# A change to a kernel

A Trainium2 kernel in raw Bass. Each change is traced through the code before it is run; then its result is given, and at the end why.

## The inputs

From the reference program:

~~~python
kernel_name = 'mk_seq_preln_d2_jaxref_r4_b30a8e'
~~~

The reference program's inputs, by name, type and shape:

~~~text
L0_attn_X: float32 [8, 512, 256]
L0_attn_W_Q: float32 [256, 256]
L0_attn_W_K: float32 [256, 256]
L0_attn_W_V: float32 [256, 256]
L0_ffn_Wr: float32 [8, 256]
L0_ffn_br: float32 [8]
L0_ffn_W1: float32 [8, 1024, 256]
L0_ffn_b1: float32 [8, 1024]
L0_ffn_W2: float32 [8, 256, 1024]
L0_ffn_b2: float32 [8, 256]
L1_attn_Wqkv: float32 [768, 256]
L1_attn_Wo: float32 [256, 256]
L1_ffn_wqkv: float32 [2, 256, 1536]
L1_ffn_q_scale: float32 [2, 64]
L1_ffn_k_scale: float32 [2, 64]
L1_ffn_wo: float32 [2, 512, 256]
L1_ffn_ln_g: float32 [2, 256]
L1_ffn_ln_b: float32 [2, 256]
L1_ffn_w1: float32 [2, 256, 1364]
L1_ffn_b1: float32 [2, 1364]
L1_ffn_w2: float32 [2, 682, 256]
L1_ffn_b2: float32 [2, 256]
~~~

## The kernel

This version passes the check below. Parts that the changes do not touch are left out, as marked.

~~~python
from contextlib import ExitStack
import numpy as np
import concourse.bass as bass
from concourse import mybir
F32 = mybir.dt.float32
F32R = mybir.dt.float32r
BF16 = mybir.dt.bfloat16
I32 = mybir.dt.int32
U32 = mybir.dt.uint32
ALU = mybir.AluOpType
ACT = mybir.ActivationFunctionType
AX = mybir.AxisListType.X
P = 128
B, L, D = 8, 512, 256
NT = L // P
DC = D // P
NS = 2
# ... lines 18 to 40 left out
        last = chain.mark(dve.bn_stats(stats[:, t, 6 * i:6 * i + 6], src))
    return last
def row_stats(dve, chain, var_ready, parts, stats, mv, ve, done=0):
    for t in range(done, NT):
        last = tile_stats(dve, chain, parts, stats, t)
# ... lines 46 to 48 left out
        last = chain.mark(dve.bn_aggr(mv[:, t, :], stats[:, t, 0:6 * n]))
    chain.wait(last)
    dve.tensor_scalar(ve[:, :], mv[:, :, 1], EPS, None, ALU.add).then_inc(var_ready, 1)
# ... lines 52 to 56 left out
def phase_attn0(nc, g):
    with ExitStack() as ctx:
        def sb(name, shape, dt=F32):
            return ctx.enter_context(nc.sbuf_tensor(f"a_{name}", shape, dt))
        def stream(name, shape, dt=F32):
# ... lines 62 to 78 left out
        qT, kT = stream("qT", [P, DC, L]), stream("kT", [P, DC, L])
        x2T = qT
# ... lines 81 to 86 left out
        nmax, rsum, rinv = stream("nmax", [P, NT]), stream("rsum", [P, NT]), stream("rinv", [P, NT])
# ... lines 88 to 97 left out
        scores_ready, nmax_ready, probs_ready = sem2("scores_ready"), sem2("nmax_ready"), sem2("probs_ready")
# ... lines 99 to 106 left out
        with nc.Block() as block:
# ... lines 108 to 130 left out
            def _(dve):
# ... lines 132 to 146 left out
                for pair in range(PAIRS):
# ... lines 148 to 156 left out
                    def row_max(s, qt):
                        dve.wait_ge(scores_ready[s], pair * NT + qt + 1)
                        dve.tensor_reduce(nmax[s][:, qt:qt + 1], bank[s][qt % 2][:], AX, ALU.max, negate=True)\
                           .then_inc(nmax_ready[s], 1)
# ... lines 161 to 166 left out
                    def residual(s, qt):
                        chain.step(dve.reciprocal(rinv[s][:, qt:qt + 1], rsum[s][:, qt:qt + 1]))
                        dve.wait_ge(o_psum[s], pair * NT + qt + 1)
                        dve.scalar_tensor_tensor(x[s][:, qt, :], bank[s][3][:, 0:D], rinv[s][:, qt:qt + 1],
                                                 x[s][:, qt, :], ALU.mult, ALU.add).then_inc(x1_ready[s], 1)
# ... lines 172 to 199 left out
                    for s in range(NS):
                        dve.wait_ge(logits_psum[s], pair + 1)
                        tile = (pair * NS + s) * NT
                        dve.tensor_tensor(g.logits[:, tile:tile + NT, :],
                                          bank[s][2][:, 0:NT * EXPERTS].rearrange("p (t e) -> p t e", e=EXPERTS),
                                          br[:].unsqueeze(1).to_broadcast([P, NT, EXPERTS]), ALU.add).then_inc(logits_read[s], 1)
            @block.gpsimd
            def _(pool):
# ... lines 208 to 218 left out
                for pair in range(PAIRS):
                    for i, dst in enumerate([qT, kT]):
                        for s in range(NS):
                            for j, op in enumerate([ALU.subtract, ALU.add]):
# ... lines 223 to 231 left out
            def _(act):
# ... lines 233 to 240 left out
                for pair in range(PAIRS):
# ... lines 242 to 246 left out
                    for qt in range(NT):
                        for s in range(NS):
                            act.wait_ge(nmax_ready[s], pair * NT + qt + 1)
                            if qt:
                                act.wait_ge(probsT_psum[s], pair * NT + qt)
                            act.activation(probs[s][:], bank[s][qt % 2][:], ACT.Exp, bias=nmax[s][:, qt:qt + 1],
# ... lines 253 to 261 left out
            def _(pe):
# ... lines 263 to 272 left out
                for pair in range(PAIRS):
# ... lines 274 to 291 left out
                    def scores(s, qt):
# ... lines 293 to 297 left out
                        for c in range(DC):
                            last = pe.matmul(bank[s][qt % 2][:], qT[s][:, c, qt * P:(qt + 1) * P], kT[s][:, c, :],
                                             start=c == 0, stop=c == DC - 1)
                        last.then_inc(scores_ready[s], 1)
# ... lines 302 to 340 left out
                    for qt in range(NT + 1):
                        for s in range(NS):
                            if qt < NT:
                                scores(s, qt)
# ... lines 345 to 380 left out
    def keep(self, name, shape, dt=F32):
        return self.ctx.enter_context(self.nc.sbuf_tensor(name, shape, dt))
def phase_route(nc, g):
    TE = TILES * EXPERTS
    with ExitStack() as ctx:
        def sb(name, shape, dt=F32):
            return ctx.enter_context(nc.sbuf_tensor(f"m_{name}", shape, dt))
# ... lines 388 to 396 left out
        rows, row = sb("rows", [P, TILES, EXPERTS]), sb("row", [P, TILES])
# ... lines 398 to 402 left out
        with nc.Block() as block:
# ... lines 404 to 419 left out
            def _(dve):
# ... lines 421 to 426 left out
                step(dve.tensor_reduce(best[:], g.logits[:], AX, ALU.max))
                step(dve.tensor_tensor(onehot[:], g.logits[:], over_experts(best[:]), ALU.is_equal))
                step(dve.tensor_scalar(order[:], iota[:, 0:EXPERTS], -1.0, float(EXPERTS), ALU.mult, ALU.add))
                step(dve.tensor_tensor(score[:], onehot[:], order[:].unsqueeze(1).to_broadcast([P, TILES, EXPERTS]), ALU.mult))
                step(dve.tensor_reduce(best[:], score[:], AX, ALU.max))
# ... lines 432 to 434 left out
                for e in range(EXPERTS):
                    last = chain.mark(dve.tensor_tensor_scan(upto[:, e, :], ones[:], totals[:, e, :], 0.0, ALU.mult, ALU.add))
# ... lines 437 to 440 left out
                step(dve.tensor_reduce(slots_of[:], passed[:], AX, ALU.add))
                step(dve.tensor_tensor_scan(ends[:], ones[:, 0:EXPERTS], slots_of[:], 0.0, ALU.mult, ALU.add))
# ... lines 443 to 446 left out
                step(dve.tensor_reduce(owner[:], over[:], AX, ALU.add))
                step(dve.tensor_scalar(g.owner[:], owner[:], float(EXPERTS - 1), None, ALU.min))
                step(dve.tensor_tensor(passed[:], upto[:], totals[:], ALU.subtract))
                step(dve.tensor_tensor(rows[:], rank_psum[:].rearrange("p (t e) -> p t e", e=EXPERTS),
                                       passed[:].rearrange("p e t -> p t e"), ALU.add))
                step(dve.tensor_tensor(rows[:], rows[:], base[:].unsqueeze(1).to_broadcast([P, TILES, EXPERTS]), ALU.add))
                step(dve.tensor_tensor(rows[:], rows[:], onehot[:], ALU.mult))
                step(dve.tensor_reduce(row[:], rows[:], AX, ALU.add))
# ... lines 455 to 464 left out
def phase_experts(nc, g):
    with ExitStack() as ctx:
        def sb(name, shape, dt=F32):
            return ctx.enter_context(nc.sbuf_tensor(f"m_{name}", shape, dt))
# ... lines 469 to 491 left out
        with nc.Block() as block:
# ... lines 493 to 508 left out
            def _(dve):
# ... lines 510 to 517 left out
                def finish(j):
# ... lines 519 to 521 left out
                    dve.tensor_tensor(y[:, j % 2, :].unsqueeze(1), y_bank[j % 2][:, 0:D].unsqueeze(1),
                                      g.b2[:, bass.ds(owner[j % 3], 1), :], ALU.add).then_inc(y_ready, 1)
# ... lines 524 to 587 left out
                    if j < SLOTS:
                        up(j)
                    if j:
                        down(j - 1)
        nc.all_engine_barrier(sems_to_clear=sem_range)
H1, DH1 = 16, 16
HG = 4
GROUPS = H1 // HG
HP = H1 // 2
def phase_attn1(nc, g):
    with ExitStack() as ctx:
        def sb(name, shape, dt=F32):
            return ctx.enter_context(nc.sbuf_tensor(f"c_{name}", shape, dt))
        def stream(name, shape, dt=F32):
            return [sb(f"{name}{s}", shape, dt) for s in range(NS)]
        sems = []
        def sem(name):
            sems.append(ctx.enter_context(nc.semaphore(f"c_{name}", num=LOOP_SEMS + len(sems))))
            return sems[-1]
        def sem2(name):
            return [sem(f"{name}{s}") for s in range(NS)]
        QK = 2 * D
        KEYS = NT * (NT + 1) // 2 * P
        w = sb("wqkv1", [P, DC, 3 * D])
        wo = stream("wo1", [P, DC, D])
        rope = sb("rope1", [P, NT, 2, 2, DH1])
        came = stream("came", [P, NT, D])
        xn = came
        rows_of = [stream("cx", [P, NT, D]), stream("yrow", [P, NT, D])]
        rowb = stream("rowb", [P, NT], I32)
        probsT = stream("cprobsT", [P, 2, 2, KEYS])
        early = [a[:].rearrange("p c i k -> p (c i k)") for a in probsT]
        xnT = [a[:, NT * D:NT * D + DC * L].rearrange("p (c l) -> p c l", l=L) for a in early]
        cosed = [a[:, NT * D + DC * L:NT * D + DC * L + QK] for a in early]
        sined = [a[:, NT * D + DC * L + QK:NT * D + DC * L + 2 * QK] for a in early]
        qhl = stream("qhl", [P, H1, 4, DH1], F32R)
        khl = stream("khl", [P, H1, 4, DH1], F32R)
        qT, kT = stream("cqT", [P, HP, L], F32R), stream("ckT", [P, HP, L], F32R)
        v = stream("cv", [P, NT, H1, 2 * DH1])
        CHUNKS = H1 // 2
        raw = sb("raw", [P, CHUNKS, L])
        y0 = [raw[:, 2 * s:2 * s + 2].rearrange("p a n -> p (a n)").rearrange("p (t n) -> p t n", n=D) for s in range(NS)]
        o, oT = sb("o", [P, NT, NS, CHUNKS, 2 * DH1]), xnT
        stats, mv = stream("cstats", [P, NT, 6]), stream("cmv", [P, NT, 2])
        ve, rstd = stream("cve", [P, NT]), stream("crstd", [P, NT])
# ... lines 633 to 638 stand in the diff
        end_bank = [bank[s][i] for s in range(NS) for i in range(2)]
        c_in, c_set = g.once("c_in"), g.once("c_set")
        y_in = [g.once(f"rows_in{s}") for s in range(NS)]
        x_stored, y_stored = ([g.once(f"{n}_stored{s}") for s in range(NS)] for n in ("x3", "y0"))
        first_in, row_first = g.once("x1_first_in"), g.once("row_first")
        x_in, row_copied, y0_ready = sem2("cx_in"), sem2("row_copied"), sem2("y0_ready")
        var2_ready, rstd2_ready = sem2("cvar2"), sem2("crstd2")
        x2_ready, dve_chain, var_ready, rstd_ready = sem2("x2_ready"), sem("c_chain"), sem2("cvar"), sem2("crstd")
        xn_ready, xnT_psum, xnT_ready = sem2("cxn_ready"), sem2("cxnT_psum"), sem2("cxnT_ready")
        qk_psum, v_psum, v_ready = sem2("cqk_psum"), sem2("cv_psum"), sem2("cv_ready")
        turned, rotated, high_ready = sem2("turned"), sem2("rotated"), sem2("high_ready")
        q_split, k_split = sem2("q_split"), sem2("k_split")
        qkT_psum, qkT_ready = sem2("qkT_psum"), sem2("qkT_ready")
        scores_ready, nmax_ready, probs_ready = sem2("cscores"), sem2("cnmax_r"), sem2("cprobs_r")
        nmax_high, nmax_split, nmaxT_psum, nmaxT_ready = sem("nmax_high"), sem("nmax_split"), sem("nmaxT_psum"), sem("nmaxT_ready")
        nmax_rows = [sem2(f"nmax_rows{i}") for i in range(2)]
        turned_scores, banned_out, pv_done, o_ready = sem2("turned_scores"), sem2("banned_out"), sem("pv_done"), sem("o_ready")
        oT_psum, oT_ready, raw_ready, raw_psum = sem2("oT_psum"), sem2("oT_ready"), sem("raw_ready"), sem("raw_psum")
        wo_psum, x3_ready = sem2("wo_psum"), sem2("x3_ready")
        sem_range = range(sems[0].num, sems[-1].num + 1)
        assert len(sem_range) == len(sems)
        turns = [(s, t) for t in range(NT) for s in range(NS)]
        LAG = 3
        def head(s, c, i):
            return 4 * (c // 2) + (c % 2 ^ s) + 2 * i
        PER_CHUNK = 6
        units = [(c, qt, i, n) for c in range(CHUNKS) for qt, i, n in ((3, 0, 1), (3, 1, 1), (2, 0, 1), (2, 1, 1), (1, 0, 2), (0, 0, 2))]
        pieces = [(c, i, kts) for c in range(CHUNKS) for kts in ((0,), (1,), (3, 2)) for i in range(2)]
        UNITS = len(units)
        assert UNITS == len(pieces) == CHUNKS * PER_CHUNK
        key_start = [sum(NT - j for j in range(kt)) * P for kt in range(NT)]
        MAX_LAG, SCORE_LAG = 3, 11
        rotation = []
        for u in range(UNITS + MAX_LAG):
            if u < UNITS:
                rotation += [("scores", u, s) for s in range(NS)]
            if u >= PER_CHUNK - 1 + MAX_LAG and (u - MAX_LAG) % PER_CHUNK == PER_CHUNK - 1:
                rotation.append(("maxima", (u - MAX_LAG) // PER_CHUNK, 0))
        def score_place(what, u, s=0):
            return score_bank[rotation.index((what, u, s)) % 4]
        def turned_place(j, s):
            return turned_bank[(NS * j + s) % 3]
        def gather(pool, s, pair):
            for t in range(NT):
                pool.indirect_dma_start(rows_of[pair % 2][s][:, t, :], None, g.ys_d,
                                        bass.IndirectOffsetOnAxis(ap=rowb[s][:, t:t + 1], axis=0)).then_inc(y_in[s], 16)
        with nc.Block() as block:
            @block.sync
            def _(sp):
                for s in range(NS):
                    sp.dma_start(came[s][:], g.x1_d[s].rearrange("(t p) n -> p t n", p=P)).then_inc(first_in, 16)
                sp.dma_start(w[:], g.Wqkv1T.rearrange("(c p) n -> p c n", p=P)).then_inc(c_in, 16)
                sp.dma_start(rope[:], g.rope1).then_inc(c_in, 16)
                for s in range(NS):
                    sp.dma_start(wo[s][:], g.Wo1T[s].rearrange("(c p) n -> p c n", p=P)).then_inc(c_in, 16)
                sp.wait_ge(first_in, 16 * NS)
                sp.wait_ge(c_in, 64)
            @block.gpsimd
            def _(pool):
                for s in range(NS):
                    pool.tensor_copy(rowb[s][:], g.row_of[:, s * NT:(s + 1) * NT]).then_inc(row_first, 1)
                pool.wait_ge(row_first, NS)
                for s in range(NS):
                    gather(pool, s, 0)
# ... lines 703 to 719 stand in the diff
                for pair in range(PAIRS):
                    for s in range(NS):
                        if pair + 1 < PAIRS:
                            sp.wait_ge(xnT_psum[s], pair * DC + DC)
                            sp.dma_start(came[s][:], g.x1_d[pair * NS + (NS + s)].rearrange("(t p) n -> p t n", p=P)).then_inc(x_in[s], 16)
                    for c in range(CHUNKS):
                        sp.wait_ge(nmaxT_ready, pair * CHUNKS + c + 1)
                        for s in range(NS):
                            for i in range(2):
                                h, row = head(s, c, i), 2 * (2 * s + i)
                                r = 64 * (h % 2) + 2 * DH1
                                sp.dma_start(qT[s][r:r + 2, h // 2, :].bitcast(F32), nmaxT[row:row + 2, c % 2, :].bitcast(F32)).then_inc(nmax_rows[c % 2][s], 16)
                    for s in range(NS):
                        sp.wait_ge(x3_ready[s], pair * NT + NT)
                        sp.dma_start(g.x3_d[pair * NS + s].rearrange("(t p) n -> p t n", p=P), rows_of[pair % 2][s][:]).then_inc(x_stored[s], 16)
                    for s in range(NS):
                        sp.wait_ge(y0_ready[s], pair * NT + NT)
                        sp.dma_start(g.y_d[0][pair * NS + s].rearrange("(t p) n -> p t n", p=P), y0[s]).then_inc(y_stored[s], 16)
            @block.gpsimd
            def _(pool):
                for pair in range(PAIRS):
                    def power_first(s, trip):
                        pool.wait_ge(var_ready[s], trip + 1)
                        pool.tensor_tensor(rstd[s][:], ve[s][:], g.minus_half[:, 0:NT], ALU.pow).then_inc(rstd_ready[s], 1)
                    def power_second(s):
                        pool.wait_ge(var2_ready[s], pair + 1)
                        pool.tensor_tensor(rstd[s][:], ve[s][:], g.minus_half[:, 0:NT], ALU.pow).then_inc(rstd2_ready[s], 1)
                    if pair == 0:
                        for s in range(NS):
                            power_first(s, 0)
                    def low_q(s, t):
                        pool.wait_ge(high_ready[s], pair * (2 * NT) + 2 * t + 1)
                        src, high = cosed[s][:, 0:D].rearrange("p (h d) -> p h d", d=DH1), qhl[s][:, :, 0, :]
                        pool.tensor_tensor(qhl[s][:, :, 1, :], src, high.bitcast(F32), ALU.subtract).then_inc(q_split[s], 1)
                    for t in range(NT):
                        for s in range(NS):
                            pool.wait_ge(turned[s], pair * (3 * NT) + 3 * (t + 1))
                            pool.tensor_tensor(cosed[s][:], cosed[s][:], sined[s][:], ALU.add).then_inc(rotated[s], 1)
                            if t or s:
                                low_q(*((s - 1, t) if s else (NS - 1, t - 1)))
                    low_q(NS - 1, NT - 1)
                    if pair + 1 < PAIRS:
                        for s in range(NS):
                            pool.wait_ge(y_in[s], (pair + 1) * (16 * NT))
                            first = (pair + 1) * (NS * NT) + s * NT
                            pool.tensor_copy(rowb[s][:], g.row_of[:, first:first + NT]).then_inc(row_copied[s], 1)
# ... lines 766 to 770 left out
                    def split_maxima(c):
                        for s in range(NS):
                            pool.wait_ge(nmax_ready[s], pair * UNITS + PER_CHUNK * (c + 1))
                        if c >= 2:
                            pool.wait_ge(nmaxT_psum, pair * CHUNKS + c - 1)
                        src = nmax[:, c % 2].rearrange("p t s i -> p t (s i)")
                        high, low = (nmax_hl[:, c % 2, :, a:2 * NS * 2:2] for a in range(2))
                        pool.tensor_copy(high, src).then_inc(nmax_high, 1)
                        pool.wait_ge(nmax_high, pair * CHUNKS + c + 1)
# ... lines 780 to 786 left out
                    for u in range(UNITS + SCORE_LAG + 1):
                        c, k = divmod(u - PER_CHUNK, PER_CHUNK)
                        if k == 0 and 0 <= c < CHUNKS:
# ... lines 790 to 800 left out
            def _(dve):
                chain = Chain(dve, dve_chain)
                for pair in range(PAIRS):
                    x = rows_of[pair % 2]
                    def first_norm(trip):
                        rows = rows_of[trip % 2]
                        for s in range(NS):
                            if trip:
                                dve.wait_ge(x_in[s], trip * 16)
                            dve.wait_ge(y_in[s], trip * (16 * NT) + 16 * NT)
                            dve.tensor_tensor(rows[s][:], came[s][:], rows[s][:], ALU.add).then_inc(x2_ready[s], 1)
                            dve.wait_ge(x2_ready[s], trip + 1)
                            row_stats(dve, chain, var_ready[s], lambda t: [rows[s][:, t, :]], stats[s], mv[s], ve[s])
                        for s in range(NS):
                            for ins in normalised_rows(dve, rstd_ready[s], trip + 1, lambda t: [rows[s][:, t, :]], mv[s], rstd[s],
                                                       lambda t: [xn[s][:, t, :]]):
                                ins.then_inc(xn_ready[s], 1)
                    def measure(s, done=0):
                        row_stats(dve, chain, var2_ready[s], lambda t: [x[s][:, t, :]], stats[s], mv[s], ve[s], done)
                    def norm(s):
                        for ins in normalised_rows(dve, rstd2_ready[s], pair + 1, lambda t: [x[s][:, t, :]], mv[s], rstd[s],
                                                   lambda t: [y0[s][:, t, :]]):
                            ins.then_inc(y0_ready[s], 1)
                    def turn(s, t):
                        if t == 1 and pair:
                            dve.wait_ge(y_stored[s], pair * 16)
                        dve.wait_ge(qk_psum[s], pair * NT + t + 1)
                        if t:
                            dve.wait_ge(k_split[s], pair * NT + t)
                            dve.wait_ge(q_split[s], pair * NT + t)
                        def heads(a):
                            return a.rearrange("p (i h d) -> p i h d", i=2, d=DH1)
                        src, out = heads(bank[s][0][:]), heads(sined[s][:])
                        dve.tensor_tensor(heads(cosed[s][:]), src, rope[:, t, :, 0, :].unsqueeze(2).to_broadcast([P, 2, H1, DH1]),
                                          ALU.mult).then_inc(turned[s], 1)
                        for a in range(2):
                            dve.tensor_tensor(out[:, :, :, a::2], src[:, :, :, 1 - a::2],
                                              rope[:, t, :, 1, a::2].unsqueeze(2).to_broadcast([P, 2, H1, DH1 // 2]),
                                              ALU.mult).then_inc(turned[s], 1)
                    def parts(s, t):
                        dve.wait_ge(rotated[s], pair * NT + t + 1)
                        if t:
                            dve.wait_ge(qkT_psum[s], pair * (4 * NT) + 4 * t)
                        k = cosed[s][:, D:QK].rearrange("p (h d) -> p h d", d=DH1)
                        dve.wait_ge(high_ready[s], pair * (2 * NT) + 2 * (t + 1))
                        dve.tensor_tensor(khl[s][:, :, 3, :], k, khl[s][:, :, 0, :].bitcast(F32), ALU.subtract).then_inc(k_split[s], 1)
                    def row_max(s, u):
                        c, qt, i, n = units[u]
# ... lines 849 to 856 stand in the diff
                        out = o[:, k // 2, :, 4 * (k % 2):4 * (k % 2) + 4].rearrange("p s c (i d) -> p s (c i) d", d=DH1)
                        inv = rinv[:, k, :].rearrange("p (s h) -> p s h", s=NS).unsqueeze(3)
                        chain.step(dve.reciprocal(inv, heads[:, :, :, DH1:DH1 + 1]))
                        dve.tensor_tensor(out, heads[:, :, :, 0:DH1], inv.to_broadcast([P, NS, H1 // NS, DH1]), ALU.mult).then_inc(o_ready, 1)
                    if pair == 0:
                        first_norm(0)
                    for i in range(len(turns) + 1):
                        if i < len(turns):
                            turn(*turns[i])
                        if i:
                            parts(*turns[i - 1])
                    for u in range(UNITS):
                        for s in range(NS):
                            row_max(s, u)
                    if pair + 1 < PAIRS:
                        first_norm(pair + 1)
                    for k in range(2 * NT):
                        outputs(k)
                    def residual(s, t):
                        dve.wait_ge(wo_psum[s], pair * NT + t + 1)
                        dve.tensor_tensor(x[s][:, t, :], bank[s][t % 2][:, 0:D], x[s][:, t, :], ALU.add).then_inc(x3_ready[s], 1)
                    def ahead(s, t):
                        dve.wait_ge(x3_ready[s], pair * NT + t + 1)
                        tile_stats(dve, chain, lambda t: [x[s][:, t, :]], stats[s], t)
                    for t in range(NT):
                        residual(0, t)
                        if t:
                            ahead(0, t - 1)
                    residual(1, 0)
                    dve.wait_ge(x3_ready[0], pair * NT + NT)
                    measure(0, NT - 1)
                    residual(1, 1)
                    ahead(1, 0)
                    residual(1, 2)
                    ahead(1, 1)
                    norm(0)
                    residual(1, 3)
                    ahead(1, 2)
                    dve.wait_ge(x3_ready[1], pair * NT + NT)
                    measure(1, NT - 1)
                    norm(1)
            @block.scalar
            def _(act):
                for pair in range(PAIRS):
                    for s in range(NS):
                        for c in range(DC):
                            act.wait_ge(xnT_psum[s], pair * DC + c + 1)
                            act.activation(xnT[s][:, c, :], bank[s][2 + c][:], ACT.Copy).then_inc(xnT_ready[s], 1)
                    def qkT_out(s, t, i):
                        act.wait_ge(qkT_psum[s], pair * (4 * NT) + 4 * t + i + 1)
                        dst = (qT, kT)[i // 2][s]
# ... lines 908 to 928 left out
                    def maxima_out(c):
                        act.wait_ge(nmaxT_psum, pair * CHUNKS + c + 1)
                        if c >= 2:
                            for s in range(NS):
                                act.wait_ge(nmax_rows[c % 2][s], pair * (16 * CHUNKS) + 32 * (c // 2))
                        act.activation(nmaxT[:, c % 2, :], score_place("maxima", c)[0:32, :].bitcast(F32R), ACT.Copy).then_inc(nmaxT_ready, 1)
                    def exps(s, j):
                        c, i, kts = pieces[j]
                        act.wait_ge(turned_scores[s], pair * UNITS + j + 1)
                        if j % PER_CHUNK == 0 and c >= 2:
                            act.wait_ge(pv_done, pair * (3 * CHUNKS) + 3 * (c - 1))
                        k0, w = key_start[min(kts)], sum((NT - kt) * P for kt in kts)
                        act.activation(probsT[s][:, c % 2, i, k0:k0 + w], turned_place(j, s)[:, 0:w], ACT.Exp).then_inc(probs_ready[s], 1)
                    def raw_out(c):
                        act.wait_ge(pv_done, pair * (3 * CHUNKS) + 3 * (c + 1))
                        act.activation(raw[:, c, :], sum_bank[:], ACT.Copy).then_inc(raw_ready, 1)
# ... lines 945 to 958 left out
            def _(pe):
                for pair in range(PAIRS):
# ... lines 961 to 965 left out
                                last = pe.transpose(bank[s][2 + c][:, t * P:(t + 1) * P], xn[s][:, t, c * P:(c + 1) * P], g.ident[:])
                            last.then_inc(xnT_psum[s], 1)
                    def project(s, t):
                        if t == 0:
                            pe.wait_ge(xnT_ready[s], pair * DC + DC)
                            if pair:
                                pe.wait_ge(x3_ready[s], pair * NT)
                        else:
                            pe.wait_ge(turned[s], pair * (3 * NT) + 3 * t)
                        for c in range(DC):
                            last = pe.matmul(bank[s][0][:], xnT[s][:, c, t * P:(t + 1) * P], w[:, c, 0:QK], start=c == 0, stop=c == DC - 1)
                        last.then_inc(qk_psum[s], 1)
                    def project_v(s, t):
                        if t:
                            pe.wait_ge(v_ready[s], pair * NT + t)
                        for c in range(DC):
                            last = pe.matmul(bank[s][1][:, 0:D], xnT[s][:, c, t * P:(t + 1) * P], w[:, c, QK:3 * D], start=c == 0, stop=c == DC - 1)
                        last.then_inc(v_psum[s], 1)
                    def flip_qk(s, t, which):
                        pe.wait_ge((q_split, k_split)[which][s], pair * NT + t + 1)
                        for i in (2 * which, 2 * which + 1):
                            if 4 * t + i >= 2:
                                pe.wait_ge(qkT_ready[s], pair * (4 * NT) + 4 * t + i - 1)
                            out = bank[s][2 + i % 2]
                            for a in range(4):
                                p = 4 * (i % 2) + a
                                src = (qhl, khl)[i // 2][s][:, 2 * p:2 * p + 2].rearrange("p h a d -> p (h a d)")
                                last = pe.transpose(out[:, a * P:(a + 1) * P].bitcast(F32R), src, identr[:])
                            last.then_inc(qkT_psum[s], 1)
                    def free_place(what, u, s=0):
                        n = rotation.index((what, u, s))
                        if n >= 4:
                            was, v, r = rotation[n - 4]
                            if was == "scores":
                                pe.wait_ge(nmax_ready[r], pair * UNITS + v + 1)
                            else:
                                pe.wait_ge(nmaxT_ready, pair * CHUNKS + v + 1)
                    def scores(u):
                        c, qt, i0, n = units[u]
                        for s in range(NS):
                            if u == 0:
                                pe.wait_ge(qkT_ready[s], pair * (4 * NT) + 4 * NT)
                                pe.wait_ge(v_ready[s], pair * NT + NT)
                            free_place("scores", u, s)
                        wide = max(2, qt + 1) * P
                        for i in range(n):
# ... lines 1012 to 1028 stand in the diff
                        for t in range(NT):
                            last = pe.transpose(score_place("maxima", c)[0:32, t * P:(t + 1) * P].bitcast(F32R), nmax_hl[:, c % 2, t, :], identr[:])
                        last.then_inc(nmaxT_psum, 1)
                    def scores_turned(j):
                        c, i, kts = pieces[j]
                        for s in range(NS):
                            if j % PER_CHUNK == 0:
                                pe.wait_ge(nmax_rows[c % 2][s], pair * (16 * CHUNKS) + 32 * (c // 2 + 1))
                            m = NS * j + s - 3
                            if m >= 0:
                                pe.wait_ge(probs_ready[m % NS], pair * UNITS + m // NS + 1)
                        for kt in kts:
                            q0 = min(kt, NT - 2)
                            at = 2 * P if kt == NT - 1 else 0
                            for s in range(NS):
                                h = head(s, c, i)
                                r, p = slice(64 * (h % 2), 64 * (h % 2) + 64), h // 2
                                last = pe.matmul(turned_place(j, s)[:, at - (kt - q0) * P:at + (NT - kt) * P], kT[s][r, p, kt * P:(kt + 1) * P],
                                                 qT[s][r, p, q0 * P:L], start=True, stop=True)
                                if kt == kts[-1]:
                                    last.then_inc(turned_scores[s], 1)
                    def output(c, part):
                        for s in range(NS):
                            pe.wait_ge(banned_out[s], pair * (NT * CHUNKS) + NT * c + (1, 2, 4)[part])
                        if part == 0 and c:
                            pe.wait_ge(raw_ready, pair * CHUNKS + c)
                        for kt in ((0,), (1,), (2, 3))[part]:
                            for i in range(2):
                                for s in range(NS):
                                    h = head(s, c, i)
                                    r, n = 32 * (2 * i + s), (NT - kt) * P
                                    last = pe.matmul(sum_bank[r:r + 32, kt * P:L], v[s][:, kt, h, :],
                                                     probsT[s][:, c % 2, i, key_start[kt]:key_start[kt] + n],
                                                     start=kt == 0, stop=kt == NT - 1, tile_position=(0, r))
                        last.then_inc(pv_done, 1)
                    if pair == 0:
                        for s in range(NS):
                            transposes(s, 0)
                    for i in range(len(turns) + LAG):
                        for j, work in enumerate((project, project_v)):
                            if i >= LAG:
                                flip_qk(*turns[i - LAG], j)
                            if i < len(turns):
                                work(*turns[i])
                    for u in range(UNITS + SCORE_LAG + 3):
                        if u < UNITS:
                            scores(u)
# ... lines 1076 to 1083 left out
                    pe.wait_ge(raw_ready, pair * CHUNKS + CHUNKS)
                    for k in range(2 * NT):
                        if k >= 4:
                            pe.wait_ge(o_ready, pair * (2 * NT) + k - 3)
                        for i in range(4):
                            last = pe.transpose(end_bank[k % 4][:, i * P:(i + 1) * P], raw[:, 4 * (k % 2) + i, k // 2 * P:(k // 2 + 1) * P], g.ident[:])
# ... lines 1090 to 1118 left out
def phase_layers(nc, g):
    LAYERS = 2
    TRIPS = LAYERS * PAIRS
    with ExitStack() as ctx:
        def sb(name, shape, dt=F32):
            return ctx.enter_context(nc.sbuf_tensor(f"l_{name}", shape, dt))
        def stream(name, shape, dt=F32):
# ... lines 1126 to 1139 left out
        def weight(name, shape):
            raw, low = paired(f"{name}_raw", shape, f"{name}_low", shape)
            return raw, [low, sb(f"{name}_high", shape, F32R)]
# ... lines 1143 to 1161 left out
        qT = [flipped[:, s, 0:HP2, :] for s in range(NS)]
        probsT = flipped[:, :, HP2:UC, :].rearrange("p s a (b n) -> p s a b n", n=P)
        kT = stream("kT", [P, HP2, L])
# ... lines 1165 to 1174 left out
        UNITS = HP2 * NT
        nmax, rsum, rinv = stream("nmax", [P, UNITS, 2]), stream("rsum", [P, UNITS, 2]), stream("rinv", [P, UNITS, 2])
# ... lines 1177 to 1189 left out
        scores_ready, nmax_ready, probs_ready, normed = sem2("scores"), sem2("nmax_r"), sem2("probs_r"), sem2("normed")
# ... lines 1191 to 1201 left out
        def blocks_of(u):
            return slice(0, 4) if units[0][u][1] else slice(0, 4, 2)
# ... lines 1204 to 1220 left out
        def split_loads(layer):
            srcs = [g.w1d[layer].rearrange("(c p) n -> p c n", p=P),
                    g.w2d[layer][0:WHOLE].rearrange("(c p) n -> p c n", p=P), g.w2d[layer][WHOLE:HID]]
            return [(raw, src) for (raw, _, _), src in zip(halves, srcs)]
# ... lines 1225 to 1266 left out
        with nc.Block() as block:
# ... lines 1268 to 1302 left out
            def _(pool):
                for pair in range(TRIPS):
                    layer, trip = divmod(pair, PAIRS)
                    def add(s, t, j):
                        cols = slice(j * INNER, (j + 1) * INNER)
                        pool.wait_ge(turned[s], pair * (6 * NT) + 6 * t + 3 * (j + 1))
                        pool.tensor_tensor(rot[s][t % 2][:, cols], rot[s][t % 2][:, cols], rot2[s][:, cols], ALU.add).then_inc(added[s], 1)
                    for i in range(len(turns) + 1):
                        if i < len(turns):
                            add(*turns[i], 0)
# ... lines 1313 to 1317 left out
                        if i < len(turns):
                            add(*turns[i], 1)
# ... lines 1320 to 1325 left out
                    def split_weights(k):
                        raw, low, high = halves[k % len(halves)]
                        if k == 0:
                            pool.wait_ge(late_in, (layer + 1) * LATE_ALL)
                        if k < len(halves):
                            pool.tensor_copy(high, raw).then_inc(late_high, 1)
                        else:
                            pool.wait_ge(late_high, layer * len(halves) + k - len(halves) + 1)
                            pool.tensor_tensor(low, raw, high.bitcast(F32), ALU.subtract).then_inc(late_split, 1)
# ... lines 1335 to 1348 left out
                    for s in range(NS):
# ... lines 1350 to 1354 left out
                        for t in range(NT):
                            pool.tensor_tensor(y[s][:, t, :], y[s][:, t, :], b2[:], ALU.add).then_inc(biased[s], 1)
                            if layer:
                                pool.wait_ge(biased[s], pair * NT + t + 1)
                                pool.tensor_tensor(y[s][:, t, :], y[s][:, t, :], hn[s][:, t, :], ALU.add).then_inc(xadded[s], 1)
            @block.vector
            def _(dve):
# ... lines 1362 to 1369 left out
                for pair in range(TRIPS):
                    layer, trip = divmod(pair, PAIRS)
                    def norms(s, t):
                        if t:
                            dve.wait_ge(rooted[s], pair * NT + t)
                        chain.step(dve.tensor_reduce(ss[s][:], heads(squares[s]), AX, ALU.add))
# ... lines 1376 to 1400 left out
                    def row_max(s, u):
# ... lines 1402 to 1404 left out
                        dve.wait_ge(scores_ready[s], pair * UNITS + u + 1)
                        if u >= 3:
                            dve.wait_ge(pT_psum, pair * UNITS + u - 2)
                        ban = g.mask[:, 3 - n:3, :].rearrange("p a b -> p (a b)")
                        for h in range(2):
                            dve.tensor_tensor_reduce(probs[s][:, held(u), h, 0:n * P], bank[s][u % 2][:, 2 * P * h:2 * P * h + n * P], ban, -1.0, 3e38,
                                                     ALU.add, ALU.min, nmax[s][:, u, h:h + 1]).then_inc(nmax_ready[s], 1)
# ... lines 1412 to 1433 left out
                    def residual(s, t):
                        dve.wait_ge(wo_psum[s], pair * NT + t + 1)
                        dve.wait_ge(pT_psum, pair * UNITS + UNITS - 2 + t // 2)
                        dve.tensor_tensor(y[s][:, t, :], bank[s][t % 2][:, 0:D], came[s][:, t, :], ALU.add).then_inc(y1_ready[s], 1)
# ... lines 1438 to 1462 left out
                    def scale_rows(s):
                        for c in range(DC):
                            dve.wait_ge(hT_psum[s], pair * DC + c + 1)
                            dve.tensor_scalar(hT[s][:, c, 1:L + 1], bank[s][c][:], lng[:, 0, c:c + 1], lng[:, 1, c:c + 1], ALU.mult, ALU.add)\
# ... lines 1467 to 1472 left out
                    def gated(s, c):
                        r = rows(c)
                        dve.wait_ge(gate_ready[s], pair * UC + c + 1)
                        dve.scalar_tensor_tensor(uT[s][0:r, c, :], bank[s][2 * (c % 2)][0:r, :], b1[0:r, 0, c:c + 1], gate[s][0:r, c % 2, :],
                                                 ALU.add, ALU.mult).then_inc(u_done[s], 1)
# ... lines 1478 to 1502 left out
                    for s in range(NS):
                        for t in range(NT):
# ... lines 1505 to 1509 left out
                            dve.tensor_tensor(y[s][:, t, :], bank[s][t % 2][:, 0:D], y[s][:, t, :], ALU.add).then_inc(y2_ready[s], 1)
# ... lines 1511 to 1513 left out
            def _(act):
# ... lines 1515 to 1518 left out
                for pair in range(TRIPS):
# ... lines 1520 to 1523 left out
                    def qT_out(s, t):
                        act.wait_ge(qkT_psum[s], pair * (2 * NT) + 2 * t + 1)
                        act.activation(qT[s][:, :, t * P:(t + 1) * P], bank[s][3][:].rearrange("p (a b) -> p a b", b=P), ACT.Copy)\
                           .then_inc(qkT_ready[s], 1)
                    def kT_out(s, t):
                        act.wait_ge(qkT_psum[s], pair * (2 * NT) + 2 * t + 2)
                        src = bank[s][kT_bank(t)][:].rearrange("p (a b) -> p a b", b=P)
                        act.activation(kT[s][:, :, t * P:(t + 1) * P], src, ACT.Copy).then_inc(qkT_ready[s], 1)
# ... lines 1532 to 1560 left out
                    def exps(s, u):
                        w = units[s][u][1]
                        n = (1 + min(w, 1)) * P
                        for h in range(2):
                            act.wait_ge(nmax_ready[s], pair * (2 * UNITS) + 2 * u + h + 1)
                            act.activation(probs[s][:, held(u), h, 0:n], probs[s][:, held(u), h, 0:n], ACT.Exp,
                                           bias=nmax[s][:, u, h:h + 1], scale=-1.0, accum_out=rsum[s][:, u, h:h + 1]).then_inc(probs_ready[s], 1)
# ... lines 1568 to 1620 left out
            def _(pe):
# ... lines 1622 to 1628 left out
                for pair in range(TRIPS):
# ... lines 1630 to 1661 left out
                    def scores(u, streams=range(NS)):
                        for s in streams:
# ... lines 1664 to 1666 left out
                            if u >= 2:
                                pe.wait_ge(nmax_ready[s], pair * (2 * UNITS) + 2 * (u - 1))
                        for h in range(2):
                            for s in streams:
                                cp, w, half = units[s][u]
                                k0, n = (w - 1, 2) if w else (0, 1)
                                r, p = slice(DH2 * half, DH2 * (half + 1)), 2 * cp + h
                                last = pe.matmul(bank[s][u % 2][:, 2 * P * h:2 * P * h + n * P], qT[s][r, p, w * P:(w + 1) * P],
                                                 kT[s][r, p, k0 * P:(k0 + n) * P], start=True, stop=True)
                                if h == 1:
                                    last.then_inc(scores_ready[s], 1)
                    def flip(u):
# ... lines 1679 to 1684 left out
                        for s in range(NS):
                            for h in range(2):
                                for k in range(1 + min(units[s][u][1], 1)):
                                    at = (4 * s + 2 * h + k) * DH2
                                    for a in range(2):
                                        r = slice(DH2 * a, DH2 * (a + 1))
                                        last = pe.transpose(turned_banks[:, a, at:at + DH2], probs[s][r, held(u), h, k * P:(k + 1) * P], g.ident[r, r])
                        last.then_inc(pT_psum, 1)
                    def output(u):
# ... lines 1694 to 1699 left out
                        for h in range(2):
                            for k in range(n):
                                for s in range(NS):
                                    half = units[s][u][2]
                                    head = (2 * (2 * cp + h) + half) * DH2
                                    at = (2 * s + h) * P
                                    last = pe.matmul(bank[u // 2 % 2][3][DH2 * half:DH2 * (half + 1), at:at + P], v[s][:, k0 + k, head:head + DH2],
                                                     probsT[:, s, u % 2, 2 * h + k, :], start=k == 0, stop=k == n - 1, tile_position=(0, DH2 * half))
# ... lines 1708 to 1717 left out
                    for i in range(len(turns) + LAG):
                        if i >= len(turns) + LAG - NS:
                            for u in range(2):
                                scores(u, [i - (len(turns) + LAG - NS)])
# ... lines 1722 to 1726 left out
                    def attended(s, t):
                        pe.wait_ge(oT_ready, pair * (UNITS // 2) + UNITS // 2 - NT + t + 1)
                        if t < 2:
                            pe.wait_ge(nmax_ready[s], pair * (2 * UNITS) + 2 * (UNITS - 1 + t))
# ... lines 1731 to 1735 left out
                    for u in range(UNITS + OUT_LAG):
                        if 0 <= u - FLIP_LAG < UNITS:
                            flip(u - FLIP_LAG)
                        if 2 <= u < UNITS:
                            scores(u)
# ... lines 1741 to 1786 left out
def shape_tables():
# ... lines 1788 to 1809 left out
    half = np.arange(0, dh, 2, dtype=f)
    invf = (f(1.0) / f(10000.0) ** (half / f(dh))).astype(f)
    fr = (np.arange(L, dtype=f)[:, None] * invf[None, :]).astype(f)
    fr = np.concatenate([fr, fr], axis=-1)
    base = ((half + f(0.4 * dh)) / f(1.4 * dh)).astype(f)
# ... lines 1815 to 1826 left out
    ban = np.stack([a > cc, cc > a], axis=1) * -1e30
    masks = np.concatenate([np.eye(P)[:, None, :], ban], axis=1)
    t["mask"] = np.concatenate([masks, np.roll(masks, P // 2, axis=0)], axis=1).astype(f)
# ... lines 1830 to 1833 left out
def build(nc, g):
    with g.ctx:
        g.ident, g.shift = g.keep("ident", [P, P]), g.keep("shift", [P, 2, P])
        g.mask, g.minus_half = g.keep("mask", [P, 6, P], BF16), g.keep("minus_half", [P, 2 * H2])
# ... lines 1838 to 1845 left out
        with nc.sbuf_tensor("mask_f32", [P, 6, P], F32) as mask_f32, nc.Block() as block:
# ... lines 1847 to 1851 left out
            def _(dve):
                dve.wait_ge(tables_in, 48)
                dve.tensor_copy(g.mask[:], mask_f32[:]).then_inc(tables_in, 1)
                dve.wait_ge(tables_in, 49)
        with ExitStack() as experts:
            def sb(name, shape, dt=F32):
                return experts.enter_context(nc.sbuf_tensor(name, shape, dt))
# ... lines 1859 to 1869 left out
def kernel(**inputs):
# ... lines 1871 to 1879 left out
    laid_out = {
# ... lines 1881 to 1891 left out
        "ident_d": tables["ident"], "shift_d": tables["shift"], "mask_d": tables["mask"],
# ... lines 1893 to 1906 left out
~~~

## The check

Each version is built for the chip and then run in the instruction-level simulator with its race detector on. The run must end, and the outputs must be finite and agree with the reference within bounds. A version can fail by a data race, a semaphore race, a deadlock, NaN or inf, wrong values, a read of memory that it has not written, or a refusal by the build. The simulator fills memory that was never written with NaN and refuses most reads of bytes that still belong to an earlier tile.

## Change 1, to the kernel above

~~~diff
--- before.py
+++ after.py
@@ -633,6 +633,7 @@
         rinv = sb("crinv", [P, 2 * NT, H1])
         nmax, nmax_hl, nmaxT = sb("cnmax", [P, 2, NT, NS, 2]), sb("nmax_hl", [P, 2, NT, 32], F32R), sb("nmaxT", [32, 2, L], F32R)
         identr = sb("identr", [P, P], F32R)
+        later = sb("later", [P, NT, P], BF16)
         bank = [[ctx.enter_context(nc.psum_tensor(f"cbank{s}{i}", [P, L], F32)) for i in range(4)]
                 for s in range(NS)]
         score_bank, turned_bank, sum_bank = bank[0], bank[1][0:3], bank[1][3]
@@ -703,17 +704,19 @@
             @block.vector
             def _(dve):
                 dve.tensor_copy(identr[:], g.ident[:]).then_inc(c_set, 1)
+                dve.memset(later[:, 0:NT - 1, :], 0.0).then_inc(c_set, 1)
+                dve.tensor_copy(later[:, NT - 1, :], g.mask[:, 2, :]).then_inc(c_set, 1)
                 for s in range(NS):
                     dve.memset(v[s][:], 0.0).then_inc(c_set, 1)
                 for s in range(NS):
-                    dve.wait_ge(c_set, 1 + NS)
+                    dve.wait_ge(c_set, 3 + NS)
                     dve.memset(v[s][:, :, :, DH1:DH1 + 1], 1.0).then_inc(c_set, 1)
                 for s in range(NS):
                     dve.memset(qhl[s][:, :, 2, :].bitcast(F32), 0.0).then_inc(c_set, 1)
                     dve.memset(khl[s][:, :, 2, 2:DH1].bitcast(F32), 0.0).then_inc(c_set, 1)
                     dve.memset(khl[s][:, :, 2, 0:2].bitcast(F32), 1.0).then_inc(c_set, 1)
                 dve.memset(nmax_hl[:].bitcast(F32), 0.0).then_inc(c_set, 1)
-                dve.wait_ge(c_set, 2 + 5 * NS)
+                dve.wait_ge(c_set, 4 + 5 * NS)
         with nc.Block() as block:
             @block.sync
             def _(sp):
@@ -849,8 +852,14 @@
                         dve.wait_ge(scores_ready[s], pair * UNITS + u + 1)
                         if u % PER_CHUNK == 0 and c >= 2:
                             dve.wait_ge(nmax_split, pair * CHUNKS + c - 1)
-                        S = score_place("scores", u, s)[:].rearrange("p (h k) -> p h k", h=n)[:, :, 0:(qt + 1) * P]
-                        dve.tensor_reduce(nmax[:, c % 2, qt, s, i:i + n], S, AX, ALU.max, negate=True).then_inc(nmax_ready[s], 1)
+                        wide = (qt + 1) * P
+                        ban = later[:, (NT - 1 - qt):NT, :].rearrange("p a b -> p (a b)")
+                        if pair * UNITS + u:
+                            dve.wait_ge(nmax_ready[s], pair * UNITS + u)
+                        for h in range(n):
+                            last = dve.tensor_tensor_reduce(raw[:, CHUNKS - NS + s, h * 2 * P:h * 2 * P + wide], score_place("scores", u, s)[:, h * 2 * P:h * 2 * P + wide], ban, -1.0, 3e38,
+                                                            ALU.add, ALU.min, nmax[:, c % 2, qt, s, i + h:i + h + 1])
+                        last.then_inc(nmax_ready[s], 1)
                     def outputs(k):
                         dve.wait_ge(raw_psum, pair * (2 * NT) + k + 1)
                         heads = end_bank[k % 4][:].rearrange("p (h s d) -> p s h d", s=NS, d=2 * DH1)
@@ -1012,17 +1021,10 @@
                             for s in range(NS):
                                 h = head(s, c, i0 + i)
                                 r, p = slice(64 * (h % 2), 64 * (h % 2) + 64), h // 2
-                                pe.matmul(score_place("scores", u, s)[:, i * 2 * P:i * 2 * P + wide], qT[s][r, p, qt * P:(qt + 1) * P],
-                                          kT[s][r, p, 0:wide], start=True, stop=False)
-                            for half in range(2):
-                                for s in range(NS):
-                                    h = head(s, c, i0 + i)
-                                    r = slice(64 * (h % 2), 64 * (h % 2) + 64)
-                                    at = i * 2 * P + qt * P
-                                    last = pe.matmul(score_place("scores", u, s)[:, at:at + P], g.mask[r, 3 * half, :], g.mask[r, 3 * half + 2, :],
-                                                     start=False, stop=half == 1)
-                                    if half == 1 and i == n - 1:
-                                        last.then_inc(scores_ready[s], 1)
+                                last = pe.matmul(score_place("scores", u, s)[:, i * 2 * P:i * 2 * P + wide], qT[s][r, p, qt * P:(qt + 1) * P],
+                                                 kT[s][r, p, 0:wide], start=True, stop=True)
+                                if i == n - 1:
+                                    last.then_inc(scores_ready[s], 1)
                     def flip_maxima(c):
                         free_place("maxima", c)
                         pe.wait_ge(nmax_split, pair * CHUNKS + c + 1)
~~~

### Trace

1. The hunks.
- Hunk 1 adds SBUF tensor `later` [P, NT, P] BF16, 4*128*2 = 1024 bytes per partition.
- Hunk 2 fills `later` (a memset of blocks 0..2, a copy of `g.mask[:, 2, :]` into block 3), and raises two `c_set` waits by 2.
- Hunk 3 replaces the `tensor_reduce` of `row_max` by `n` calls of `tensor_tensor_reduce`, with scratch in `raw[:, CHUNKS - NS + s]` (chunks 6 and 7), a wait on `nmax_ready[s]`, and one increment on the last call.
- Hunk 4 drops the mask matmuls from PE `scores`. The main matmul becomes `stop=True` and carries `scores_ready`.

2. `c_set` counts. identr 1, later 2, v memsets 2: 5 = `3 + NS`. Then the ones 2, the `qhl`/`khl` memsets 6, and nmax_hl 1: 14 = `4 + 5 * NS`. The wait of 5 covers both v memsets, since all five increments precede the ones in queue order and count to exactly 5. Both writes of `later` are inside the 14, in a Block before the main one. `g.mask` was filled in `build` under `tables_in` 49. The first reader of `later` is `row_max`, on the same engine after `dve.wait_ge(c_set, 4 + 5 * NS)`.

3. Is the new mask the old mask? The removed matmuls gave eye.T @ mask[2] over 64 partitions, plus the rolled half, so S[q,k] += mask[2][q,k] in block qt. `mask[:, 2]` is `cc > a` times -1e30. For qt=3, `later[:, 0:4]` is three zero blocks and the ban; for qt=1, `later[:, 2:4]`; for qt=0, `later[:, 3:4]`, 128 columns. The ban always falls on block qt. Widths are 512, 384, 256 and 128, equal to `wide` in each case.

4. Operation. The layers phase uses the same call with `-1.0, 3e38, ALU.add, ALU.min` and then `ACT.Exp` with `scale=-1.0` and bias nmax, so out = -(s+ban) and the accumulator is min(-s) = -max. This is what `negate=True` gave. One input is in PSUM, the other is BF16 in SBUF, and the output is F32 in SBUF; all start at partition 0. The Trainium skill's PSUM page allows VectorE one tensor input from PSUM, which is the case here. Masked values of 1e30 are finite, and nothing reads the scratch values.

5. Columns. n=1: h=0 only, `nmax[..., i:i+1]`. n=2 (qt 1, 0): PSUM offsets 0 and 256, matching PE `i * 2 * P`; for qt=0, PE writes 256 columns and DVE reads 128. Everything read is written by a `start=True` matmul.

6. PE side. Each unit increments `scores_ready[s]` once, at `i == n - 1`, as before. The second matmul's start clears has_written bits of the bank but not data, and the first group is closed. Heads of s=0 and s=1 have opposite parity, so different row tiles, but different banks; within one s, `+ 2 * i` keeps parity. No wait went with the removed block. The banks `score_place` names feed only maxima; turned scores are computed separately and banned through `banned_out`.

7. `nmax_ready`. One increment per unit and stream, so the pool's `pair * UNITS + PER_CHUNK * (c + 1)` and `free_place`'s `v + 1` still fit. The new DVE wait: u=0 pair 0 none; u=1 waits 1; u=47 waits 47; pair 1 u=0 waits 48. Each is the previous unit of the same s, already issued, so no deadlock, and it orders the scratch overwrite.

8. With n=2 only h=1 increments. Can the h=0 write of nmax or its PSUM read still be open when h=1 signals? The skill's VectorE page says the next op does not start until the pipeline empties, except that a next op that is not held starts earlier, with a warning that this gap is not a data-visibility fence for a same-engine read. Here nothing on DVE reads h=0's result; the two calls write disjoint scratch (0..255 and 256..511) and disjoint nmax columns. Consumers on other engines wait for the later instruction of a strict FIFO. A finish of h=1 with h=0 still open is not indicated, though the page does not state it as a completion guarantee. Some risk stays with how the detector credits it.

9. Scratch against the previous pair. PE transposes read chunks 4..7 for odd k; DVE `outputs(7)` waits `raw_psum` of `pair * 8 + 8` before the next pair's `row_max`. ACT's `raw_out` precedes those transposes through `raw_ready`. `y0` uses chunks 0..3 only, so the store DMA is disjoint.

10. Scratch inside one pair: does `raw_out(6)` on ACT meet `row_max(0, 42..47)`, which also writes chunk 6? `raw_out(6)` waits `pv_done` 21, so `output(6, 2)`, which waits `banned_out` 4*6+4 = 28. Pool runs `split_maxima(7)` at u=48, and that waits `nmax_ready` 48 for both streams. The pool loop runs to u=59 = 47+12, which has room for a ban of piece j at u = j+11, so piece 41 falls at 52, after 48. On PE, rotation puts maxima 7 at u=50; the loop runs to 61 = 47+14, which places `output(6, 2)` near 55. The placing lines are left out, but both printed ranges agree. `raw_out(7)` depends directly on chunk 7's maxima. For c ≤ 5 the target is not scratch.

11. Space. w 6144, wo 4096, rope 1024, came/cx/yrow 24576, rowb 32, probsT 40960, qhl/khl 16384, qT/kT 65536, v 16384, raw 16384, o 8192, stats and the like 320, rinv 512, nmax group 5248, identr 512: 206304. With `later` 207328. Printed globals: ident 512, shift 1024, mask 1536, about 3.1 KiB with minus_half, giving roughly 210.5 kB of about 212,800 bytes. Some globals are left out, so about 2 KiB of slack cannot be confirmed; routing results such as `row_of` (160 bytes) are small.

12. Weighing. Values, counts and bank use hold. The riskiest access is scratch chunk 6 against `raw_out(6)`, closed by `pool.wait_ge(nmax_ready[s], pair * UNITS + PER_CHUNK * (c + 1))` for c=7. Residual risks are a detector report on the unsignalled h=0 call and a full SBUF. The forecast is a pass.

Verdict before the run: it passes the check (chance of passing: 77 in 100).

### Result

The version passed the check. It also gave the right result on a Trainium2 chip.

## Why change 1 passed

A near version failed with a data race:

~~~text
RaceCondition: Single-core race (core 0)
WRITE(c_masked) without proper synchronization with prior op WRITE(c_masked) which is DVE instruction #633, but this WRITE is only synchronized with DVE instructions through #632.
[cut]
~~~

From that version to this one:

~~~diff
--- before.py
+++ after.py
@@ -634,5 +634,5 @@
         nmax, nmax_hl, nmaxT = sb("cnmax", [P, 2, NT, NS, 2]), sb("nmax_hl", [P, 2, NT, 32], F32R), sb("nmaxT", [32, 2, L], F32R)
         identr = sb("identr", [P, P], F32R)
-        later, masked = sb("later", [P, NT, P], BF16), sb("masked", [P, L], BF16)
+        later = sb("later", [P, NT, P], BF16)
         bank = [[ctx.enter_context(nc.psum_tensor(f"cbank{s}{i}", [P, L], F32)) for i in range(4)]
                 for s in range(NS)]
@@ -855,6 +855,8 @@
                         wide = (qt + 1) * P
                         ban = later[:, (NT - 1 - qt):NT, :].rearrange("p a b -> p (a b)")
+                        if pair * UNITS + u:
+                            dve.wait_ge(nmax_ready[s], pair * UNITS + u)
                         for h in range(n):
-                            last = dve.tensor_tensor_reduce(masked[:, 0:wide], score_place("scores", u, s)[:, h * 2 * P:h * 2 * P + wide], ban, -1.0, 3e38,
+                            last = dve.tensor_tensor_reduce(raw[:, CHUNKS - NS + s, h * 2 * P:h * 2 * P + wide], score_place("scores", u, s)[:, h * 2 * P:h * 2 * P + wide], ban, -1.0, 3e38,
                                                             ALU.add, ALU.min, nmax[:, c % 2, qt, s, i + h:i + h + 1])
                         last.then_inc(nmax_ready[s], 1)
~~~

The place most likely to break is the discarded elementwise output of `tensor_tensor_reduce`: nothing reads it, yet every call writes it.

In the near version all calls of both streams wrote one `masked[:, 0:wide]` with no wait for the call before to complete. The message reports a `WRITE(c_masked)` synchronised only through DVE #632 while the earlier write is #633. It names neither unit; the first calls for s=0 and s=1 are a likely pair. The two `h` calls of an n=2 unit also overlapped there.

The passing version separates these writes three ways. `CHUNKS - NS + s` gives stream 0 chunk 6 and stream 1 chunk 7. `h * 2 * P` puts the second call at column 256, clear of a first call at most 256 wide. `dve.wait_ge(nmax_ready[s], pair * UNITS + u)` waits for the stream's previous unit: 1 for u=1, 47 for u=47, 48 for pair 1's u=0.

The deciding rule comes from the message: overlapping DVE writes need a wait or an explicit drain even on one queue. The Trainium skill warns that the drain does not make a same-engine read-after-write safe; for two writes it does not say so. No chip run of the near version is shown; harm there is unlikely, since those bytes are never read.

The trace in hindsight. Step 7 decided it: the new wait "orders the scratch overwrite", with thresholds 1, 47 and 48 that recount correctly. Step 8 adds that the two `h` calls write disjoint columns. 

Step 12 ranked chunk 6 against `raw_out(6)` as riskiest, whereas the near run failed on DVE's own scratch writes. Step 10 rested on inferred places for the ban and `output` calls, step 9 on a left-out `raw_psum` increment, and step 11 on unprinted globals.

The pass settles three doubts for the checker: SBUF space suffices, the unsignalled `h=0` call is accepted, and no race over chunks 6 and 7 is reported.

To carry over. When a fused reduce adds a discarded elementwise output, check every pair of writes to that scratch, including those on one engine: each overlapping pair needs a semaphore wait or an explicit drain between the two, or the calls need disjoint bytes.
